# A change to a kernel

A Trainium2 kernel in raw Bass. Each change is traced through the code before it is run; then its result is given, and at the end why.

## The inputs

The reference program's inputs, by name, type and shape:

~~~text
L0_attn_x: float32 [8, 512, 128]
L0_attn_wq: float32 [128, 128]
L0_attn_bq: float32 [128]
L0_attn_wk: float32 [128, 128]
L0_attn_bk: float32 [128]
L0_attn_wv: float32 [128, 128]
L0_attn_bv: float32 [128]
L0_attn_wc: float32 [128, 128]
L0_attn_bc: float32 [128]
L0_ffn_router_w: float32 [8, 128]
L0_ffn_router_b: float32 [8]
L0_ffn_experts_inter: float32 [7, 128, 512]
L0_ffn_experts_out: float32 [7, 512, 128]
L1_attn_Wq: float32 [128, 128]
L1_attn_bq: float32 [128]
L1_attn_Wk: float32 [128, 128]
L1_attn_bk: float32 [128]
L1_attn_Wv: float32 [128, 128]
L1_attn_bv: float32 [128]
L1_attn_Wo: float32 [128, 128]
L1_attn_bo: float32 [128]
L1_ffn_signatures_raw: float32 [64, 128]
L1_ffn_knot_values: float32 [8]
L1_ffn_temperature: float32 [1]
L1_ffn_compress_w1: float32 [128, 32]
L1_ffn_compress_b1: float32 [32]
L1_ffn_compress_w2: float32 [32, 2]
L1_ffn_compress_b2: float32 [2]
L1_ffn_spline_w1: float32 [64, 2, 16]
L1_ffn_spline_b1: float32 [64, 16]
L1_ffn_spline_w2: float32 [64, 16, 1]
L1_ffn_spline_b2: float32 [64, 1]
L1_ffn_directions: float32 [64, 128]
L1_ffn_norm_gamma: float32 [128]
L1_ffn_norm_beta: float32 [128]
L1_ffn_output_scale: float32 [1]
L2_attn_Wq: float32 [128, 1024]
L2_attn_Wk: float32 [128, 1024]
L2_attn_Wv: float32 [128, 1024]
L2_attn_Wo: float32 [1024, 128]
L2_attn_bo: float32 [128]
L2_ffn_W: float32 [32, 128, 128]
L2_ffn_b: float32 [32, 128]
L2_ffn_ids: int32 [8]
L2_ffn_weights: float32 [8]
L3_attn_Wq: float32 [128, 128]
L3_attn_bq: float32 [128]
L3_attn_Wk: float32 [128, 128]
L3_attn_bk: float32 [128]
L3_attn_Wv: float32 [128, 128]
L3_attn_bv: float32 [128]
L3_ffn_gate_w: float32 [8, 128]
L3_ffn_w_up: float32 [8, 128, 512]
L3_ffn_w_down: float32 [8, 512, 128]
~~~

## The kernel

This version passes the check below. Parts that the changes do not touch are left out, as marked.

~~~python
from collections import namedtuple
from contextlib import ExitStack
import numpy as np
import concourse.bass as bass
import concourse.mybir as mybir
F32 = mybir.dt.float32
BF16 = mybir.dt.bfloat16
I32 = mybir.dt.int32
ALU = mybir.AluOpType
ACT = mybir.ActivationFunctionType
AX = mybir.AxisListType
P = 128
D = 128
B, L = 8, 512
TB = L // P
NT = B * TB
BT = 4
# ... lines 18 to 28 left out
    def free(self, ins):
        ins.then_inc(self.sem, 1)
        self.n += 1
# ... lines 32 to 35 left out
def semaphores(nc, names):
    for n in names.split():
        if n not in ALL_SEMS.made:
            ALL_SEMS.made[n] = ALL_SEMS.ctx.enter_context(nc.semaphore(n))
    return namedtuple("Semaphores", names)(*[ALL_SEMS.made[n] for n in names.split()])
# ... lines 41 to 46 left out
    def __init__(self, nc, ctx, G, s, tag, psum=None, n=1):
        sb = lambda name, shape, dt=F32: ctx.enter_context(nc.sbuf_tensor(f"{tag}_{name}", shape, dt))
        self.nc, self.G, self.s = nc, G, s
        self.n, self.tiles = n, n * TB
        self.xb = sb("xb", [P, self.tiles, D])
# ... lines 52 to 55 left out
        self.xn = sb("xn", [P, self.tiles, D])
# ... lines 57 to 69 left out
    def tile_statistics(self, dve, do, src, k=0):
        for t in range(k * TB, k * TB + TB):
            do.free(dve.bn_stats(self.stats[:, t, :], src[:, t, :]))
    def aggregate(self, dve, do, k=0):
# ... lines 74 to 79 left out
    def scale(self, dve, turn, src, dst, k=0):
        dve.wait_ge(self.s.rstd_ready, turn)
        for t in range(k * TB, k * TB + TB):
            dve.tensor_scalar(dst[:, t, :], src[:, t, :], self.mv[:, t, 0:1], self.rstd[:, t:t + 1],
                              ALU.subtract, ALU.mult).then_inc(self.s.xn_ready, 1)
# ... lines 85 to 105 left out
    sb = lambda n, shape, dt=F32: ctx.enter_context(nc.sbuf_tensor(n, shape, dt))
    G = Shared()
    G.x, G.minus_half = sb("x", [P, NT + TB, D]), sb("minus_half", [P, TB])
    G.ident, G.ident16 = sb("ident", [P, P]), sb("ident16", [P, P], BF16)
    G.WcT, G.bcomb = sb("WcT", [D, D]), sb("bcomb", [P, D])
    G.M, G.gateT = sb("M", [D, KINDS, D]), sb("gateT", [D, KINDS])
    G.route = sb("route", [D, KINDS + NCT + COMP_H])
    G.table = sb("table", [NCT, T_ALL])
    G.knots, G.inv_temp, G.out_scale = sb("knots", [P, KINDS]), sb("inv_temp", [P, 1]), sb("out_scale", [P, 1])
    G.cb1, G.cw2, G.cb2 = sb("cb1", [P, COMP_H]), sb("cw2", [P, 2, COMP_H]), sb("cb2", [P, 2])
    G.half_gamma, G.half_beta, G.desc = sb("half_gamma", [P, D]), sb("half_beta", [P, D]), sb("desc", [P, KINDS])
# ... lines 117 to 136 left out
            def _(act):
                load_linear(act)
                load_spline(act)
                load_segment(act)
                act.wait_ge(linear.gate_loaded, 16)
                act.wait_ge(segment.seg_loaded, 128)
# ... lines 143 to 158 left out
            def _(pe):
                pe.wait_ge(s.made, 1)
                turn_adapters(pe)
                multiply_linear(pe)
            @block.vector
            def _(dve):
                combine_adapters(dve)
                make_signatures(dve)
                copy_linear(dve)
# ... lines 168 to 174 left out
            def _(sp):
                for q in range(4):
                    sp.dma_start(out.rearrange("b (t p) d -> p (b t) d", p=P)[
                        :, q * NT // 4:(q + 1) * NT // 4, :],
                        G.x[:, q * NT // 4:(q + 1) * NT // 4, :]).then_inc(s.stored, 16)
                sp.wait_ge(s.stored, 64)
# ... lines 181 to 199 left out
        do = Chain(dve, s.sum_chain)
# ... lines 201 to 217 left out
        N = Norm(nc, ctx, G, s, tag, n=NB)
# ... lines 219 to 235 left out
                def _(pool):
                    N.gpsimd(pool)
                @block.scalar
                def _(act):
                    N.scalar(act)
# ... lines 241 to 270 left out
    E, I = up.shape[0], up.shape[1]
# ... lines 272 to 295 left out
    G.before = ctx.enter_context(nc.sbuf_tensor("before", [P, KINDS, KINDS], F32))
# ... lines 297 to 300 left out
        pool.affine_select(out=G.before[:], in_=G.before[:], compare_op=ALU.is_gt, fill=0.0, base=0,
                           pattern=[[1, KINDS], [-1, KINDS]], channel_multiplier=0
                           ).then_inc(s.before_made, 1)
# ... lines 304 to 309 left out
        sb = lambda n, shape, dt=F32: ctx.enter_context(nc.sbuf_tensor(f"{tag}_{n}", shape, dt))
# ... lines 311 to 313 left out
        N = Norm(nc, ctx, G, s, tag, [psT[:]], n=NB)
# ... lines 315 to 361 left out
                def _(pool):
                    N.gpsimd(pool)
                @block.scalar
                def _(act):
                    N.scalar(act)
                    act.wait_ge(s.shifted, 1)
                    act.activation(probs[:], probs[:], ACT.Exp).then_inc(s.exp_ready, 1)
# ... lines 369 to 386 left out
    sb = lambda n, shape, dt=F32: ctx.enter_context(nc.sbuf_tensor(n, shape, dt))
    G.routerT, G.router_b = sb("routerT", [D, KINDS]), sb("router_b", [P, KINDS])
    G.upto, G.ones = sb("upto", [P, P]), sb("ones", [P, P])
    G.batch_no = sb("batch_no", [P, NT])
# ... lines 391 to 397 left out
        pool.affine_select(out=G.upto[:], in_=G.ones[:], compare_op=ALU.is_ge, fill=0.0, base=0,
                           pattern=[[1, P]], channel_multiplier=-1).then_inc(s.upto_made, 1)
# ... lines 400 to 405 left out
    I = inp["L0_ffn_experts_inter"].shape[2]
# ... lines 407 to 409 left out
        sb = lambda n, shape, dt=F32: ctx.enter_context(nc.sbuf_tensor(f"{tag}_{n}", shape, dt))
# ... lines 411 to 454 left out
                    def _(pool):
                        N.gpsimd(pool)
                    @block.scalar
                    def _(act):
                        N.scalar(act)
                        act.wait_ge(s.xnT_ready, NB)
                        act.activation(xnT_all[:, bass.ds(b * (NB * L), NB * L)], N.xnT[:], ACT.Copy).then_inc(s.a_chain, 1)
                        act.wait_ge(s.shifted, 1)
                        act.activation(probs[:], probs[:], ACT.Exp).then_inc(s.exp_ready, 1)
# ... lines 464 to 546 left out
                    def _(sp):
                        for e in range(E):
                            sp.dma_start(weight[:, e, :], rows_dram[e, bass.ds(b * L, L)].partition_broadcast(P)
                                         ).then_inc(s.weights_here, 16)
                        sp.wait_ge(s.weights_here, 16 * E)
                    @block.scalar
                    def _(act):
                        act.activation(xm[:], xnT_all[:, bass.ds(b * L, L)], ACT.Copy).then_inc(s.x_here, 1)
                        act.wait_ge(s.hidden_used, E * C)
                        act.activation(sumT[:], sumT_ps[:], ACT.Copy).then_inc(s.sumT_ready, 1)
# ... lines 557 to 596 left out
    sb = lambda n, shape, dt=F32: ctx.enter_context(nc.sbuf_tensor(n, shape, dt))
    G.seg_w = {n: sb(f"seg_{n}", [D, D]) for n in ("wq", "wk", "wv", "wc")}
    G.seg_bq, G.seg_bk = sb("seg_bq", [D, 1]), sb("seg_bk", [D, 1])
    G.seg_bv, G.seg_bc = sb("seg_bv", [P, D]), sb("seg_bc", [P, D])
    G.seg_P = sb("seg_P", [P, SB, TB, P])
# ... lines 602 to 613 left out
def segment_attention(nc, G, tag):
    SEG = 32
    NS = L // SEG
    ST = P // SEG
    SCALE = float(np.float32(1.0) / np.sqrt(np.float32(8)))
    with ExitStack() as ctx:
        sb = lambda n, shape, dt=F32: ctx.enter_context(nc.sbuf_tensor(f"{tag}_{n}", shape, dt))
        pb = lambda n: [ctx.enter_context(nc.psum_tensor(f"{tag}_ps_{n}{j}", [P, 512], F32)) for j in range(SB)]
# ... lines 622 to 624 left out
        N = Norm(nc, ctx, G, s, tag, [x[:] for x in k_ps], n=SB)
# ... lines 626 to 628 left out
        pT = sb("pT", [P, SB, TB, SEG])
# ... lines 630 to 634 left out
        with nc.Fori(0, B // SB) as b:
            with nc.Block() as block:
                @block.vector
                def _(dve):
# ... lines 639 to 666 left out
                    for j in batches:
# ... lines 668 to 672 left out
                        for i in range(ST):
                            rows = slice(i * SEG, (i + 1) * SEG)
# ... lines 675 to 701 left out
                def _(pool):
                    N.gpsimd(pool)
# ... lines 704 to 766 left out
T_ALL = T_DIR + D
def spline_prepare(nc, own, G, inp):
# ... lines 769 to 787 left out
    def make(pool):
        pool.iota(G.desc[:], pattern=[[-1, KINDS]], base=KINDS, channel_multiplier=0,
                  allow_small_or_imprecise_dtypes=True).then_inc(s.desc_made, 1)
        pool.wait_ge(s.desc_made, 1)
    def signatures(dve):
        do = Chain(dve, s.sp_chain)
# ... lines 794 to 813 left out
def spline_ffn(nc, G, tag):
    NR = KINDS + NCT + COMP_H
    with ExitStack() as ctx:
        sb = lambda n, shape, dt=F32: ctx.enter_context(nc.sbuf_tensor(f"{tag}_{n}", shape, dt))
# ... lines 818 to 828 left out
                    def _(dve):
                        do = Chain(dve, s.v_chain)
                        N.vector(dve, do, b)
                        dve.wait_ge(s.xn_ready, WT)
                        do(dve.tensor_copy(xn_all[:, tiles, :], N.xn[:]))
                    @block.gpsimd
                    def _(pool):
                        N.gpsimd(pool)
                    @block.scalar
                    def _(act):
                        N.scalar(act)
                        for k in range(NB):
                            act.wait_ge(s.route_psum, k + 1)
                            act.activation(route[:, bass.ds(b * WT + k * TB, TB), :], r_ps[k % 2][:, :, 0:NR], ACT.Copy
                                           ).then_inc(s.a_chain, 1)
# ... lines 844 to 856 left out
        with ExitStack() as own:
            so = lambda n, shape, dt=F32: own.enter_context(nc.sbuf_tensor(f"{tag}_{n}", shape, dt))
# ... lines 859 to 928 left out
        with ExitStack() as own:
            so = lambda n, shape, dt=F32: own.enter_context(nc.sbuf_tensor(f"{tag}_{n}", shape, dt))
# ... lines 931 to 935 left out
            rows, xnb, cb = so("rows", [P, WT, T_ALL]), so("xnb", [P, WT, D]), so("cb", [P, WT, 2])
# ... lines 937 to 967 left out
                    def _(pool):
                        N.gpsimd(pool)
# ... lines 970 to 999 left out
H, W8 = 16, 8
LANE = 64
SHIFT = 6 * W8
PRODUCTS = (("h", "h"), ("h", "m"), ("m", "h"), ("h", "l"), ("l", "h"), ("m", "m"))
def narrow_prepare(nc, ctx, G, inp, k):
    sb = lambda n, shape, dt=F32: ctx.enter_context(nc.sbuf_tensor(f"n{k}_{n}", shape, dt))
    R = f"L{k}_attn_"
    G.nw = sb("w", [D, 3 * D])
    G.nb = sb("b", [P, 3 * D])
# ... lines 1009 to 1011 left out
        G.nwo, G.nbo = sb("wo", [D, D]), sb("bo", [P, D])
        G.rope = sb("rope", [P, 2, TB, W8 // 2])
        loads += [(G.nwo[:], inp[R + "Wo"]), (G.nbo[:], row_layout(inp[R + "bo"])), (G.rope[:], inp["rope"])]
    G.lanes = [sb(f"lanes{i}", [P, TB, 2 * H, LANE], BF16) for i in range(2)]
    G.v_pad = [sb(f"v_pad{i}", [P, TB, H, 32]) for i in range(2)]
# ... lines 1017 to 1020 left out
            def _(sp):
                for to, of in loads:
                    sp.dma_start(to, of).then_inc(s.nw_loaded, 16)
                sp.wait_ge(s.nw_loaded, 16 * len(loads))
            @block.gpsimd
            def _(pool):
                do = Chain(pool, s.lanes_cleared)
                do.free(pool.memset(G.v_pad[0][:], 0.0))
                do(pool.memset(G.v_pad[1][:], 0.0))
                for i in range(2):
                    do(pool.memset(G.v_pad[i][:, :, :, W8], 1.0))
            @block.vector
            def _(dve):
                do = Chain(dve, s.lanes_set)
                do.free(dve.memset(G.lanes[0][:], 0.0))
                do(dve.memset(G.lanes[1][:], 0.0))
                for i in range(2):
                    do(dve.memset(G.lanes[i][:, :, H:, SHIFT:SHIFT + 3], 1.0))
        clear(nc, s)
def narrow_attention(nc, G, k, tag):
    once = k == 1
    QH = 4
    LAG = 2
    PLAG = 2
    HEADS = BT * H
    PAIRS = HEADS // 2
    SCALE = float(np.float32(1.0) / np.sqrt(np.float32(W8)))
    UNITS = HEADS * TB
    NA = 2 if once else 3
    BY_DVE = 3
    NP = 4
    NL, NF = 3, 3
    with ExitStack() as ctx:
        sb = lambda n, shape, dt=F32: ctx.enter_context(nc.sbuf_tensor(f"{tag}_{n}", shape, dt))
        pb = lambda n, shape, dt=F32: ctx.enter_context(nc.psum_tensor(f"{tag}_ps_{n}", shape, dt))
# ... lines 1056 to 1060 left out
        sa = [pb(f"a{i}", [P, 512]) for i in range(NA)]
        st = [pb(f"t{i}", [P, 512]) for i in range(2)]
        lanesT_ps = pb("lanesT", [P, 2, L], BF16)
        shifted_ps = pb("shiftedT", [P, 2, L], BF16) if once else None
        o_ps, ot_ps = pb("o", [P, L]), pb("ot", [P, TB, P])
        ot_flat = ot_ps[:].rearrange("p t k -> p (t k)")
        N = Norm(nc, ctx, G, s, tag, [ot_flat])
# ... lines 1068 to 1071 left out
        neg_max = sb("neg_max", [P, UNITS])
        pT = sb("pT", [P, NP, L])
# ... lines 1074 to 1080 left out
        rows = [x[:].rearrange("p t h c -> p (t h) c") for x in G.lanes]
# ... lines 1082 to 1086 left out
        def norm_T(pe, j):
# ... lines 1088 to 1150 left out
        def copy_v(pool, do, j, buf):
            pool.wait_ge(s.qkv_added, TB * (j + 1))
            if j:
                pool.wait_ge(s.pv_done, TB * H * j)
            do(pool.tensor_copy(G.v_pad[buf][:, :, :, 0:W8], qkv[:, :, 2 * H:, :]))
            pool.engine_nop().then_inc(s.v_ready, 1)
# ... lines 1157 to 1165 left out
        def copy_xnT(act, j):
            act.wait_ge(s.xnT_psum, j + 1)
            if j:
                act.wait_ge(s.qkv_psum, TB * j)
            act.activation(N.xnT[:], ot_flat, ACT.Copy).then_inc(s.xnT_ready, 1)
        with nc.Block() as block:
            @block.tensor
            def _(pe):
                norm_T(pe, 0)
                for t in range(TB):
                    qkv_product(pe, 0, t, True)
# ... lines 1177 to 1189 left out
            def _(pool):
                do = Chain(pool, s.p_chain)
                reciprocal_std(pool, 0)
                copy_v(pool, do, 0, 0)
                copy_high(pool, do, 0, 0, 0)
                copy_high(pool, do, 0, 0, 1)
            @block.scalar
            def _(act):
                copy_xnT(act, 0)
        clear(nc, s)
        with nc.Fori(0, B // BT) as b:
            tiles_of = lambda j: bass.ds(b * (BT * TB) + j * TB, TB)
            with nc.Block() as block:
                @block.tensor
                def _(pe):
                    def lanes_T(g):
                        if g:
                            pe.wait_ge(s.lanesT_ready, g)
                        j, pair = divmod(g, H // 2)
# ... lines 1209 to 1220 left out
                    def scores(n):
# ... lines 1222 to 1238 left out
                    def by_keys(n):
                        h, kt = divmod(n, TB)
# ... lines 1241 to 1254 left out
                    def product(n):
                        h, kt = divmod(n, TB)
# ... lines 1257 to 1261 left out
                        at = 32 * (h % QH)
# ... lines 1263 to 1281 left out
                    def output(j):
# ... lines 1283 to 1327 left out
                def _(dve):
# ... lines 1329 to 1336 left out
                    def maximum(n):
                        dve.wait_ge(s.score_psum, n + 1)
                        dve.tensor_reduce(neg_max[:, n:n + 1], sa[n % NA][:], AX.X, ALU.max, negate=True
                                          ).then_inc(s.max_ready, 1)
# ... lines 1341 to 1348 left out
                    def divide(q):
# ... lines 1350 to 1353 left out
                        at = q % (H // QH) * QH
# ... lines 1355 to 1358 left out
                    def add_to_x(j):
# ... lines 1360 to 1414 left out
                def _(pool):
                    do = Chain(pool, s.p_chain)
                    def normalise_first(h):
# ... lines 1418 to 1421 left out
                        pool.engine_nop().then_inc(s.rest_ready, 1)
                    for h in range(HEADS):
# ... lines 1424 to 1432 left out
                        if once:
                            pool.wait_ge(s.max_ready, TB * (h + 1))
                            part = lambda i: G.lanes[j % 2][:, :, r, SHIFT + i]
# ... lines 1436 to 1440 left out
                            pool.wait_ge(s.p_chain, do.n)
                            pool.engine_nop().then_inc(s.shift_ready, 1)
# ... lines 1443 to 1445 left out
                def _(act):
# ... lines 1447 to 1451 left out
                    def first_exp(n):
                        act.wait_ge(s.max_ready, n + 1)
                        if n >= NF * TB:
                            act.wait_ge(s.keys_psum, TB * (n // TB - NF + 1))
                        act.activation(first[:, n // TB % NF, n % TB, :], sa[n % NA][:], ACT.Exp,
                                       bias=neg_max[:, n:n + 1], accum_out=sum1[:, n:n + 1]).then_inc(s.first_ready, 1)
                    def probs(n):
                        act.wait_ge(s.keys_psum, n + 1)
                        if n >= NP:
                            act.wait_ge(s.pv_done, n - NP + 1)
                        act.activation(pT[:, n % NP, :], st[n % 2][:], ACT.Exp).then_inc(s.probs_ready, 1)
                    def copy_sums(q):
                        act.wait_ge(s.pv_done, TB * QH * (q + 1))
                        if q:
                            act.wait_ge(s.sumsT_psum, q)
                        act.activation(oT[:], o_ps[:], ACT.Copy).then_inc(s.sums_ready, 1)
                    def copy_heads(j):
# ... lines 1469 to 1471 left out
                        act.activation(aoT[:], ot_flat, ACT.Copy).then_inc(s.aoT_ready, 1)
                    if once:
                        copy_shifted(0)
                    else:
                        for i in range(LAG * TB):
                            first_exp(i)
                    for h in range(HEADS):
                        j, r = divmod(h, H)
                        for i in range(TB):
                            probs(TB * h + i)
                            if not once and h + LAG < HEADS:
                                first_exp(TB * (h + LAG) + i)
                            if i == PLAG - 1 and h % QH == 0 and h:
                                copy_sums(h // QH - 1)
                            if i == 2 and once and h + 1 < HEADS:
                                copy_shifted(h + 1)
                        if once and j and r == 1:
                            copy_heads(j - 1)
                        if r == 3:
                            copy_xnT(act, j)
                    copy_sums(HEADS // QH - 1)
                    if once:
# ... lines 1494 to 1510 stand in the diff
                for n, w in G.ww.items():
                    sp.dma_start(w[:], inp["L2_attn_" + n]).then_inc(s.ww_loaded, 16)
                sp.dma_start(G.wwo[:], inp["L2_attn_Wo"].rearrange("(c p) d -> p c d", p=P)).then_inc(s.ww_loaded, 16)
                sp.dma_start(G.wbo[:], row_layout(inp["L2_attn_bo"])).then_inc(s.ww_loaded, 16)
# ... lines 1515 to 1544 stand in the diff
        o_ps = [pb(f"o{i}", [P, 512]) for i in range(2)]
        acc_ps, misc = pb("acc", [P, 512]), pb("misc", [P, 512])
# ... lines 1547 to 1554 stand in the diff
            if j:
                act.wait_ge(s.k_psum, PB * j)
                act.wait_ge(s.v_psum, 2 * TB * j)
            act.activation(xnT[buf][:], misc[:], ACT.Copy).then_inc(s.xnT_ready, 1)
        def v_product(pe, n, buf):
            t, half = n % (2 * TB) // 2, n % 2
            pe.matmul(misc[:], xnT[buf][:, t * P:(t + 1) * P], G.ww["Wv"][:, half * 512:(half + 1) * 512],
                      start=True, stop=True).then_inc(s.v_psum, 1)
# ... lines 1563 to 1569 stand in the diff
            @block.tensor
            def _(pe):
                N.tensor(pe)
                pe.wait_ge(s.xnT_ready, 1)
                for n in range(2 * TB):
                    if n:
                        pe.wait_ge(s.v_copied, n)
                    v_product(pe, n, 0)
            @block.vector
            def _(dve):
                do = Chain(dve, s.v_chain)
                do(dve.tensor_copy(N.xb[:], G.x[:, 0:TB, :]))
                N.tile_statistics(dve, do, N.xb)
                N.aggregate(dve, do)
                N.scale(dve, 1, N.xb, N.xn)
                for n in range(2 * TB):
                    copy_v(dve, n, 0)
            @block.gpsimd
            def _(pool):
                N.gpsimd(pool)
            @block.scalar
            def _(act):
                copy_xnT(act, 0, 0)
# ... lines 1593 to 1656 stand in the diff
                        if j and pair == 0:
                            pe.wait_ge(s.out_ready, j)
                        pe.matmul(acc_ps[:], G.wwo[:, pair, :], pairT[:, g % 2, :], start=(pair == 0),
# ... lines 1660 to 1711 stand in the diff
                def _(dve):
# ... lines 1713 to 1733 stand in the diff
                        dve.wait_ge(s.outT_psum, j + 1)
# ... lines 1735 to 1809 stand in the diff
                    def copy_out(j):
                        act.wait_ge(s.acc_done, PB * (j + 1))
# ... lines 1812 to 1837 stand in the diff
ALL = ("ffn0", "attn0", "ffn0", "ffn1", "attn1", "ffn1", "ffn2", "attn2", "ffn2", "ffn3", "attn3", "ffn3")
def program(nc, inp, out, stages=ALL):
    with ExitStack() as ctx:
        ALL_SEMS.ctx, ALL_SEMS.made = ctx, {}
        G = setup(nc, ctx, inp)
        for n, stage in enumerate(stages):
            tag = f"s{n}"
            if stage == "ffn0":
                capacity_experts_ffn(nc, G, inp, tag)
            elif stage == "attn0":
                segment_attention(nc, G, tag)
            elif stage == "ffn1":
                spline_ffn(nc, G, tag)
            elif stage in ("attn1", "attn3"):
# ... lines 1852 to 1890 left out
~~~

## The check

Each version is built for the chip and then run in the instruction-level simulator with its race detector on. The run must end, and the outputs must be finite and agree with the reference within bounds. A version can fail by a data race, a semaphore race, a deadlock, NaN or inf, wrong values, a read of memory that it has not written, or a refusal by the build. The simulator fills memory that was never written with NaN and refuses most reads of bytes that still belong to an earlier tile.

## Change 1, to the kernel above

~~~diff
--- before.py
+++ after.py
@@ -1494,17 +1494,17 @@
                         copy_heads(BT - 1)
             clear(nc, s)
 WH = 64
-PLACE_ROW = 64
+NS = 2
 def wide_prepare(nc, ctx, G, inp):
     sb = lambda n, shape, dt=F32: ctx.enter_context(nc.sbuf_tensor(f"w_{n}", shape, dt))
     I = H * WH
     G.ww = {n: sb(n, [D, I]) for n in ("Wq", "Wk", "Wv")}
     G.wwo, G.wbo = sb("wo", [P, I // P, D]), sb("bo", [P, D])
-    G.q_side = [sb(f"q_side{i}", [P, L]) for i in range(4)]
-    G.k_side = [sb(f"k_side{i}", [P, L]) for i in range(4)]
-    G.hide = sb("hide", [P, P], BF16)
+    G.alibi = sb("alibi", [P, H, L])
+    slopes = (np.float32(1.0) / np.float32((2.0 ** 8) ** (1.0 / H)) ** np.arange(1, H + 1, dtype=np.float32))
     with ExitStack() as own:
-        s = semaphores(nc, "ww_loaded sides_ready")
+        s = semaphores(nc, "ww_loaded distance_ready alibi_ready")
+        distance = own.enter_context(nc.sbuf_tensor("w_distance", [P, L], F32))
         with nc.Block() as block:
             @block.sync
             def _(sp):
@@ -1515,30 +1515,32 @@
                 sp.wait_ge(s.ww_loaded, 80)
             @block.gpsimd
             def _(pool):
-                do = Chain(pool, s.sides_ready)
-                for t in G.q_side + G.k_side:
-                    do.free(pool.memset(t[:], 0.0))
-                do(pool.memset(G.hide[:], 0.0))
-                for t in G.k_side:
-                    do(pool.iota(t[PLACE_ROW:PLACE_ROW + 1, :], pattern=[[1, L]], base=0, channel_multiplier=0,
-                                 allow_small_or_imprecise_dtypes=True))
-                do(pool.affine_select(out=G.hide[:], in_=G.hide[:], compare_op=ALU.is_ge, fill=-1e30, base=0,
-                                      pattern=[[-1, P]], channel_multiplier=1))
+                do = Chain(pool, s.distance_ready)
+                do(pool.iota(distance[:], pattern=[[-1, L]], base=(TB - 1) * P, channel_multiplier=1,
+                             allow_small_or_imprecise_dtypes=True))
+                do(pool.affine_select(out=distance[:], in_=distance[:], compare_op=ALU.is_ge, fill=-1e30,
+                                      base=(TB - 1) * P, pattern=[[-1, L]], channel_multiplier=1))
+            @block.vector
+            def _(dve):
+                dve.wait_ge(s.distance_ready, 2)
+                for h in range(H):
+                    dve.tensor_scalar(G.alibi[:, h, :], distance[:], float(slopes[h]), None, ALU.mult
+                                      ).then_inc(s.alibi_ready, 1)
+                dve.wait_ge(s.alibi_ready, H)
         clear(nc, s)
 def wide_attention(nc, G, tag):
     SCALE = float(WH) ** -0.5
-    slopes = (np.float32(1.0) / np.float32((2.0 ** 8) ** (1.0 / H)) ** np.arange(1, H + 1, dtype=np.float32))
     LAG = 2
-    HEADS, PAIRS, PB = BT * H, BT * H // 2, H // 2
-    UNITS = HEADS * TB
-    NS = 4
-    NF, NP = 3, 3
-    V_PERIODS = (6, 8, 10, 12)
+    PB = H // 2
+    PAIRS = BT * PB
+    PU = 2 * TB
+    UNITS = PAIRS * PU
+    NF, NP = 3, 8
     with ExitStack() as ctx:
         sb = lambda n, shape, dt=F32: ctx.enter_context(nc.sbuf_tensor(f"{tag}_{n}", shape, dt))
         pb = lambda n, shape, dt=F32: ctx.enter_context(nc.psum_tensor(f"{tag}_ps_{n}", shape, dt))
         s = semaphores(nc, "v_chain p_chain var_ready rstd_ready xn_ready xnT_psum xnT_ready v_psum v_copied q_psum "
-                       "q_ready k_psum k_ready slope_set score_psum max_ready first_ready normal_ready keys_psum "
+                       "q_ready k_psum k_ready score_psum max_ready first_ready inverse_ready normal_ready keys_psum "
                        "probs_ready pv_done pair_ready acc_done out_ready outT_psum x_added")
         sa = [pb(f"a{i}", [P, 512]) for i in range(2)]
         st = [pb(f"t{i}", [P, 512]) for i in range(2)]
@@ -1547,8 +1549,10 @@
         N = Norm(nc, ctx, G, s, tag, [misc[:]])
         xnT = [N.xnT, sb("xnT1", [P, L])]
         vw = [sb(f"v{i}", [P, TB, H * WH]) for i in range(2)]
-        neg_max, total, rec = sb("neg_max", [P, UNITS]), sb("total", [P, UNITS]), sb("rec", [P, HEADS, TB])
-        e, pT = sb("e", [P, NF, TB, L]), sb("pT", [P, NP, L])
+        q_side = [sb(f"q_side{i}", [P, L]) for i in range(NS)]
+        k_side = [sb(f"k_side{i}", [P, L]) for i in range(NS)]
+        neg_max, total, rec = sb("neg_max", [P, UNITS]), sb("total", [P, UNITS]), sb("rec", [P, UNITS])
+        e, pT = sb("e", [P, NF, PU, L]), sb("pT", [P, NP, L])
         pairT, outT, t1 = sb("pairT", [P, 2, L]), sb("outT", [D, L]), sb("t1", [P, TB, D])
         def copy_xnT(act, j, buf):
             act.wait_ge(s.xnT_psum, j + 1)
@@ -1563,7 +1567,7 @@
         def copy_v(dve, n, buf):
             dve.wait_ge(s.v_psum, n + 1)
             if n >= 2 * TB:
-                dve.wait_ge(s.pv_done, TB * H * (n // (2 * TB)))
+                dve.wait_ge(s.pv_done, PU * PB * (n // (2 * TB)))
             t, half = n % (2 * TB) // 2, n % 2
             dve.tensor_copy(vw[buf][:, t, half * 512:(half + 1) * 512], misc[:]).then_inc(s.v_copied, 1)
         with nc.Block() as block:
@@ -1593,64 +1597,66 @@
         clear(nc, s)
         with nc.Fori(0, B // BT) as b:
             tiles_of = lambda j: bass.ds(b * (BT * TB) + j * TB, TB)
+            width = lambda t: (t + 1) * P
             with nc.Block() as block:
                 @block.tensor
                 def _(pe):
                     def project_q(g):
                         j, pair = divmod(g, PB)
-                        h = 2 * g
+                        jp, r = divmod(g - LAG - 2, PB)
                         if g:
-                            pe.wait_ge(s.k_ready, h)
-                        period = h - 3
-                        jp, r = divmod(period - 1, H)
-                        if r == 2 and jp > 0:
-                            pe.wait_ge(s.x_added, jp)
-                        if r == 4:
-                            pe.wait_ge(s.xnT_ready, jp + 1)
-                        if r in V_PERIODS:
-                            pe.wait_ge(s.v_copied, 2 * TB * jp + 2 * V_PERIODS.index(r) + 2)
-                        if j:
+                            pe.wait_ge(s.k_ready, g)
+                        if g >= LAG + 2:
+                            if r == 1 and jp:
+                                pe.wait_ge(s.x_added, jp)
+                            if r == 3:
+                                pe.wait_ge(s.xnT_ready, jp + 1)
+                            if r >= 4:
+                                pe.wait_ge(s.v_copied, 2 * TB * jp + 2 * (r - 4) + 2)
+                        if j and pair == 0:
                             pe.wait_ge(s.xnT_ready, j)
                         pe.matmul(misc[:], G.ww["Wq"][:, pair * P:(pair + 1) * P], xnT[j % 2][:], start=True, stop=True
                                   ).then_inc(s.q_psum, 1)
                     def project_k(g):
-                        pe.wait_ge(s.q_ready, 2 * g + 2)
                         j, pair = divmod(g, PB)
+                        pe.wait_ge(s.q_ready, g + 1)
                         pe.matmul(misc[:], G.ww["Wk"][:, pair * P:(pair + 1) * P], xnT[j % 2][:], start=True, stop=True
                                   ).then_inc(s.k_psum, 1)
-                    def scores(n):
-                        h, t = divmod(n, TB)
-                        pe.wait_ge(s.q_ready, h + 1)
-                        pe.wait_ge(s.k_ready, h + 1)
-                        pe.wait_ge(s.slope_set, h + 1)
-                        if n >= 2:
-                            pe.wait_ge(s.first_ready, n - 1)
-                        now, w = slice(t * P, (t + 1) * P), (t + 1) * P
-                        pe.matmul(sa[n % 2][:, 0:w], G.q_side[h % NS][:, now], G.k_side[h % NS][:, 0:w],
-                                  start=True, stop=False)
-                        pe.matmul(sa[n % 2][:, now], G.ident16[:], G.hide[:], start=False, stop=True
-                                  ).then_inc(s.score_psum, 1)
-                    def by_keys(n):
-                        h, kt = divmod(n, TB)
-                        pe.wait_ge(s.normal_ready, TB * (h + 1))
-                        if n >= 2:
-                            pe.wait_ge(s.probs_ready, n - 1)
-                        for t in range(kt, TB):
-                            last = pe.transpose(st[n % 2][:, t * P:(t + 1) * P], e[:, h % NF, t, kt * P:(kt + 1) * P],
-                                                G.ident[:])
-                        last.then_inc(s.keys_psum, 1)
-                    def product(n):
-                        h, kt = divmod(n, TB)
-                        pe.wait_ge(s.probs_ready, n + 1)
-                        g = h // 2
-                        if g >= 2 and h % 2 == 0 and kt == 0:
+                    def scores(g, t):
+                        pe.wait_ge(s.q_ready, g + 1)
+                        pe.wait_ge(s.k_ready, g + 1)
+                        for a in range(2):
+                            n = PU * g + 2 * t + a
+                            if n >= 2:
+                                pe.wait_ge(s.max_ready, n - 1)
+                            rows = slice(a * WH, (a + 1) * WH)
+                            pe.matmul(sa[a][:, 0:width(t)], q_side[g % NS][rows, t * P:(t + 1) * P],
+                                      k_side[g % NS][rows, 0:width(t)], start=True, stop=True
+                                      ).then_inc(s.score_psum, 1)
+                    def by_keys(g, kt):
+                        if kt == 0:
+                            pe.wait_ge(s.normal_ready, PU * (g + 1))
+                        for a in range(2):
+                            n = PU * g + 2 * kt + a
+                            if n >= 2:
+                                pe.wait_ge(s.probs_ready, n - 1)
+                            for t in range(kt, TB):
+                                last = pe.transpose(st[a][:, t * P:(t + 1) * P], e[:, g % NF, 2 * t + a, kt * P:(kt + 1) * P],
+                                                    G.ident[:])
+                            last.then_inc(s.keys_psum, 1)
+                    def products(g, kt):
+                        j, pair = divmod(g, PB)
+                        pe.wait_ge(s.probs_ready, PU * g + 2 * kt + 2)
+                        if g >= 2 and kt == 0:
                             pe.wait_ge(s.pair_ready, g - 1)
-                        if n and n % (TB * H) == 0:
-                            pe.wait_ge(s.v_copied, 2 * TB * (h // H))
-                        on, at = slice(kt * P, L), WH * (h % 2)
-                        c = (h % H) * WH
-                        pe.matmul(o_ps[g % 2][at:at + WH, on], vw[h // H % 2][:, kt, c:c + WH], pT[:, n % NP, on],
-                                  start=(kt == 0), stop=(kt == TB - 1)).then_inc(s.pv_done, 1)
+                        if j and pair == 0 and kt == 0:
+                            pe.wait_ge(s.v_copied, 2 * TB * j)
+                        on = slice(kt * P, L)
+                        for a in range(2):
+                            c = (2 * pair + a) * WH
+                            pe.matmul(o_ps[g % 2][a * WH:(a + 1) * WH, on], vw[j % 2][:, kt, c:c + WH],
+                                      pT[:, (PU * g + 2 * kt + a) % NP, on],
+                                      start=(kt == 0), stop=(kt == TB - 1)).then_inc(s.pv_done, 1)
                     def output(g):
                         pe.wait_ge(s.pair_ready, g + 1)
                         j, pair = divmod(g, PB)
@@ -1660,52 +1666,54 @@
                                   stop=(pair == PB - 1)).then_inc(s.acc_done, 1)
                     def out_T(j):
                         pe.wait_ge(s.out_ready, j + 1)
-                        pe.wait_ge(s.k_ready, min(HEADS, H * (j + 1) + 4))
+                        if j + 1 < BT:
+                            pe.wait_ge(s.k_ready, PB * (j + 1) + LAG + 3)
+                        else:
+                            pe.wait_ge(s.v_copied, 2 * TB * BT)
                         for t in range(TB):
                             last = pe.transpose(misc[:, t * P:(t + 1) * P], outT[:, t * P:(t + 1) * P], G.ident[:])
                         last.then_inc(s.outT_psum, 1)
                     def norm_T(j):
                         pe.wait_ge(s.xn_ready, TB * (j + 1))
-                        pe.wait_ge(s.k_ready, H * j + 8)
+                        pe.wait_ge(s.k_ready, PB * j + 3 + LAG + 2)
                         for t in range(TB):
                             last = pe.transpose(misc[:, t * P:(t + 1) * P], N.xn[:, t, :], G.ident[:])
                         last.then_inc(s.xnT_psum, 1)
-                    project_q(0)
-                    project_k(0)
-                    for i in range(TB):
-                        scores(i)
-                    project_q(1)
-                    project_k(1)
-                    for i in range(TB, LAG * TB):
-                        scores(i)
-                    for h in range(HEADS):
-                        j, r = divmod(h, H)
-                        n = TB * h
+                    for g in range(LAG + 1):
+                        project_q(g)
+                        project_k(g)
+                        if g < LAG:
+                            for t in range(TB):
+                                scores(g, t)
+                    for g in range(PAIRS):
+                        j, r = divmod(g, PB)
                         for i in range(TB):
-                            by_keys(n + i)
-                            if h + LAG < HEADS:
-                                scores(n + LAG * TB + i)
-                            if n + i:
-                                product(n + i - 1)
-                            if i == 0 and h % 2 == 1 and (h + 3) // 2 < PAIRS:
-                                project_q((h + 3) // 2)
-                            if i == 2 and h % 2 == 1 and (h + 3) // 2 < PAIRS:
-                                project_k((h + 3) // 2)
-                            if i == 1 and h % 2 == 1 and h > 1:
-                                output((h - 3) // 2)
-                            if r in V_PERIODS and i in (0, 2):
-                                v = 2 * V_PERIODS.index(r) + i // 2
-                                if i:
-                                    pe.wait_ge(s.v_copied, 2 * TB * j + v)
+                            by_keys(g, i)
+                            if g + LAG < PAIRS:
+                                scores(g + LAG, i)
+                            if i:
+                                products(g, i - 1)
+                            elif g:
+                                products(g - 1, TB - 1)
+                            if i == 0 and g + LAG + 1 < PAIRS:
+                                project_q(g + LAG + 1)
+                            if i == 1 and g + LAG + 1 < PAIRS:
+                                project_k(g + LAG + 1)
+                            if i == 2 and g:
+                                output(g - 1)
+                            if i == 2 and r == 1 and j:
+                                out_T(j - 1)
+                            if i == 2 and r == 3:
+                                norm_T(j)
+                            if i >= 2 and r >= 4:
+                                v = 2 * TB * j + 2 * (r - 4) + i - 2
+                                if i == 2:
+                                    pe.wait_ge(s.xnT_ready, j + 1)
+                                    pe.wait_ge(s.k_ready, min(PAIRS, g + LAG + 2))
                                 else:
-                                    pe.wait_ge(s.k_ready, min(HEADS, H * j + r + 4 - r % 2))
-                                    pe.wait_ge(s.xnT_ready, j + 1)
-                                v_product(pe, 2 * TB * j + v, (j + 1) % 2)
-                        if j and r == 2:
-                            out_T(j - 1)
-                        if r == 4:
-                            norm_T(j)
-                    product(UNITS - 1)
+                                    pe.wait_ge(s.v_copied, v)
+                                v_product(pe, v, (j + 1) % 2)
+                    products(PAIRS - 1, TB - 1)
                     output(PAIRS - 1)
                     out_T(BT - 1)
                 @block.vector
@@ -1713,21 +1721,29 @@
                     do = Chain(dve, s.v_chain)
                     def copy_k(g):
                         dve.wait_ge(s.k_psum, g + 1)
-                        for i in range(2):
-                            h = 2 * g + i
-                            if h >= NS:
-                                dve.wait_ge(s.score_psum, TB * (h - NS + 1))
-                            dve.tensor_copy(G.k_side[h % NS][0:WH, :], misc[i * WH:(i + 1) * WH, :]).then_inc(s.k_ready, 1)
-                    def maximum(n):
-                        dve.wait_ge(s.score_psum, n + 1)
-                        dve.tensor_reduce(neg_max[:, n:n + 1], sa[n % 2][:, 0:(n % TB + 1) * P], AX.X, ALU.max,
-                                          negate=True).then_inc(s.max_ready, 1)
-                    def normalise_probs(h):
-                        dve.wait_ge(s.first_ready, TB * (h + 1))
-                        do(dve.reciprocal(rec[:, h, :], total[:, TB * h:TB * h + TB]))
-                        for t in range(TB):
-                            part = e[:, h % NF, t, 0:(t + 1) * P]
-                            dve.tensor_scalar(part, part, rec[:, h, t:t + 1], None, ALU.mult).then_inc(s.normal_ready, 1)
+                        if g >= NS:
+                            dve.wait_ge(s.score_psum, PU * (g - NS + 1))
+                        dve.tensor_copy(k_side[g % NS][:], misc[:]).then_inc(s.k_ready, 1)
+                    def bias_and_maximum(g, t):
+                        if g >= NF and t == 0:
+                            dve.wait_ge(s.keys_psum, PU * (g - NF + 1))
+                        for a in range(2):
+                            n = PU * g + 2 * t + a
+                            h = 2 * (g % PB) + a
+                            dve.wait_ge(s.score_psum, n + 1)
+                            dve.tensor_tensor_reduce(e[:, g % NF, 2 * t + a, 0:width(t)], sa[a][:, 0:width(t)],
+                                                     G.alibi[:, h, (TB - 1 - t) * P:L], -1.0, 3e38, ALU.add, ALU.min,
+                                                     neg_max[:, n:n + 1]).then_inc(s.max_ready, 1)
+                    def invert(g):
+                        dve.wait_ge(s.first_ready, PU * (g + 1))
+                        n = PU * g
+                        dve.reciprocal(rec[:, n:n + PU], total[:, n:n + PU]).then_inc(s.inverse_ready, 1)
+                        dve.wait_ge(s.inverse_ready, g + 1)
+                    def normalise_probs(g, t):
+                        for a in range(2):
+                            n = PU * g + 2 * t + a
+                            part = e[:, g % NF, 2 * t + a, 0:width(t)]
+                            dve.tensor_scalar(part, part, rec[:, n:n + 1], None, ALU.mult).then_inc(s.normal_ready, 1)
                     def add_to_x(j):
                         x = G.x[:, tiles_of(j), :]
                         do(dve.tensor_tensor(t1[:], x, G.wbo[:].unsqueeze(1).to_broadcast([P, TB, D]), ALU.add))
@@ -1735,75 +1751,67 @@
                         dve.tensor_tensor(x, misc[:].rearrange("p (t d) -> p t d", d=D), t1[:], ALU.add
                                           ).then_inc(s.x_added, 1)
                         dve.wait_ge(s.x_added, j + 1)
-                    copy_k(0)
-                    for i in range(TB):
-                        maximum(i)
-                    copy_k(1)
-                    for i in range(TB, LAG * TB):
-                        maximum(i)
-                    normalise_probs(0)
-                    for h in range(HEADS):
-                        j, r = divmod(h, H)
-                        if h + 1 < HEADS:
-                            normalise_probs(h + 1)
+                    for g in range(LAG + 1):
+                        copy_k(g)
+                        if g < LAG:
+                            for t in range(TB):
+                                bias_and_maximum(g, t)
+                    invert(0)
+                    for t in range(TB):
+                        normalise_probs(0, t)
+                    for g in range(PAIRS):
+                        j, r = divmod(g, PB)
                         for i in range(TB):
-                            if h + LAG < HEADS:
-                                maximum(TB * (h + LAG) + i)
-                            if i == 2 and h % 2 == 1 and (h + 3) // 2 < PAIRS:
-                                copy_k((h + 3) // 2)
-                            if r == 0 and i == 1:
+                            if g + LAG < PAIRS:
+                                bias_and_maximum(g + LAG, i)
+                            if g + 1 < PAIRS:
+                                if i == 0:
+                                    invert(g + 1)
+                                normalise_probs(g + 1, i)
+                            if i == 1 and g + LAG + 1 < PAIRS:
+                                copy_k(g + LAG + 1)
+                            if i == 2 and r == 1 and j:
+                                add_to_x(j - 1)
+                            if i >= 2 and r >= 4:
+                                copy_v(dve, 2 * TB * j + 2 * (r - 4) + i - 2, (j + 1) % 2)
+                            if i == 3 and r == 1:
                                 do(dve.tensor_copy(N.xb[:], G.x[:, tiles_of(j + 1), :]))
-                            if r == 0 and i == 3:
                                 N.tile_statistics(dve, do, N.xb)
-                            if r == 1 and i == 3:
+                            if i == 0 and r == 2:
                                 N.aggregate(dve, do)
-                            if r in V_PERIODS and i in (0, 2):
-                                copy_v(dve, 2 * TB * j + 2 * V_PERIODS.index(r) + i // 2, (j + 1) % 2)
-                        if r == 3:
-                            if j:
-                                dve.wait_ge(s.xnT_psum, j)
-                            N.scale(dve, j + 1, N.xb, N.xn)
-                        if j and r == 2:
-                            add_to_x(j - 1)
+                            if i == 2 and r == 2:
+                                if j:
+                                    dve.wait_ge(s.xnT_psum, j)
+                                N.scale(dve, j + 1, N.xb, N.xn)
                     add_to_x(BT - 1)
                 @block.gpsimd
                 def _(pool):
-                    do = Chain(pool, s.p_chain)
-                    for h in range(HEADS):
-                        j, r = divmod(h, H)
-                        if r == 5:
-                            N.gpsimd(pool, j + 1)
-                            pool.wait_ge(s.rstd_ready, j + 1)
-                        if h >= NS:
-                            pool.wait_ge(s.score_psum, TB * (h - NS + 1))
-                        do(pool.memset(G.q_side[h % NS][PLACE_ROW:PLACE_ROW + 1, :], -float(slopes[r])))
-                        pool.engine_nop().then_inc(s.slope_set, 1)
+                    for j in range(BT):
+                        N.gpsimd(pool, j + 1)
                 @block.scalar
                 def _(act):
                     def copy_q(g):
                         act.wait_ge(s.q_psum, g + 1)
-                        for i in range(2):
-                            h = 2 * g + i
-                            if h >= NS:
-                                act.wait_ge(s.score_psum, TB * (h - NS + 1))
-                            act.activation(G.q_side[h % NS][0:WH, :], misc[i * WH:(i + 1) * WH, :], ACT.Copy,
-                                           scale=SCALE).then_inc(s.q_ready, 1)
-                    def exps(n):
-                        h, t = divmod(n, TB)
-                        act.wait_ge(s.max_ready, n + 1)
-                        if h >= NF:
-                            act.wait_ge(s.keys_psum, TB * (h - NF + 1))
-                        w = (t + 1) * P
-                        act.activation(e[:, h % NF, t, 0:w], sa[n % 2][:, 0:w], ACT.Exp, bias=neg_max[:, n:n + 1],
-                                       accum_out=total[:, n:n + 1]).then_inc(s.first_ready, 1)
-                    def copy_probs(n):
-                        act.wait_ge(s.keys_psum, n + 1)
-                        if n >= NP:
-                            act.wait_ge(s.pv_done, n - NP + 1)
-                        on = slice(n % TB * P, L)
-                        act.activation(pT[:, n % NP, on], st[n % 2][:, on], ACT.Copy).then_inc(s.probs_ready, 1)
+                        if g >= NS:
+                            act.wait_ge(s.score_psum, PU * (g - NS + 1))
+                        act.activation(q_side[g % NS][:], misc[:], ACT.Copy, scale=SCALE).then_inc(s.q_ready, 1)
+                    def exps(g, t):
+                        for a in range(2):
+                            n = PU * g + 2 * t + a
+                            act.wait_ge(s.max_ready, n + 1)
+                            part = e[:, g % NF, 2 * t + a, 0:width(t)]
+                            act.activation(part, part, ACT.Exp, bias=neg_max[:, n:n + 1], scale=-1.0,
+                                           accum_out=total[:, n:n + 1]).then_inc(s.first_ready, 1)
+                    def copy_probs(g, kt):
+                        for a in range(2):
+                            n = PU * g + 2 * kt + a
+                            act.wait_ge(s.keys_psum, n + 1)
+                            if n >= NP:
+                                act.wait_ge(s.pv_done, n - NP + 1)
+                            on = slice(kt * P, L)
+                            act.activation(pT[:, n % NP, on], st[a][:, on], ACT.Copy).then_inc(s.probs_ready, 1)
                     def copy_pair(g):
-                        act.wait_ge(s.pv_done, TB * 2 * (g + 1))
+                        act.wait_ge(s.pv_done, PU * (g + 1))
                         if g >= 2:
                             act.wait_ge(s.acc_done, g - 1)
                         act.activation(pairT[:, g % 2, :], o_ps[g % 2][:], ACT.Copy).then_inc(s.pair_ready, 1)
@@ -1812,26 +1820,25 @@
                         if j:
                             act.wait_ge(s.outT_psum, j)
                         act.activation(outT[:], acc_ps[:], ACT.Copy).then_inc(s.out_ready, 1)
-                    copy_q(0)
-                    for i in range(TB):
-                        exps(i)
-                    copy_q(1)
-                    for i in range(TB, LAG * TB):
-                        exps(i)
-                    for h in range(HEADS):
-                        j, r = divmod(h, H)
+                    for g in range(LAG + 1):
+                        copy_q(g)
+                        if g < LAG:
+                            for t in range(TB):
+                                exps(g, t)
+                    for g in range(PAIRS):
+                        j, r = divmod(g, PB)
                         for i in range(TB):
-                            copy_probs(TB * h + i)
-                            if h + LAG < HEADS:
-                                exps(TB * (h + LAG) + i)
-                            if i == 0 and h % 2 == 1 and (h + 3) // 2 < PAIRS:
-                                copy_q((h + 3) // 2)
-                            if i == 1 and h % 2 == 0 and h:
-                                copy_pair(h // 2 - 1)
-                        if j and r == 1:
-                            copy_out(j - 1)
-                        if r == 4:
-                            copy_xnT(act, j, (j + 1) % 2)
+                            copy_probs(g, i)
+                            if g + LAG < PAIRS:
+                                exps(g + LAG, i)
+                            if i == 0 and g + LAG + 1 < PAIRS:
+                                copy_q(g + LAG + 1)
+                            if i == 1 and g:
+                                copy_pair(g - 1)
+                            if i == 2 and r == 0 and j:
+                                copy_out(j - 1)
+                            if i == 2 and r == 3:
+                                copy_xnT(act, j, (j + 1) % 2)
                     copy_pair(PAIRS - 1)
                     copy_out(BT - 1)
             clear(nc, s)
~~~

### Trace

1. Diff, in order.
   - Prepare: `q_side`, `k_side` and `hide` leave G. `G.alibi` [P,16,512], temporary `distance` and semaphores `distance_ready`, `alibi_ready` arrive.
   - Constants: PB=8, PAIRS=32, PU=8, UNITS=256, NF=3, NP=8, NS=2.
   - Buffers: local `q_side`, `k_side`, and larger `e`, `pT`, `rec`.
   - `copy_v`: the `pv_done` count becomes `PU * PB * ...`.
   - PE: bodies and schedule go by pairs; banks `sa`, `st`, `o_ps`, `misc`, `acc_ps`.
   - DVE: `tensor_tensor_reduce`, `invert`, and new places for the norm, `copy_k`, `copy_v` and `add_to_x`.
   - Pool: only the norms remain. ACT: pairwise copies, exps in place.

2. Bias values. `distance[p,c] = 384 - c + p`. For tile t the slice starts at (3-t)*128, so local column c gives 128t + p - c, query minus key. The old row gave -slope*key, equal up to a per-query constant that softmax drops. `affine_select` keeps values >= 0; slope * -1e30 reaches at least 3.9e27 in size, finite. Pool writes both steps through the chain and `dve.wait_ge(s.distance_ready, 2)` precedes the reads; DVE ends on `alibi_ready` H. All 512 columns of each head are written.

3. Reduce operands. Is the sign right? With scale -1 and `ALU.min`, `e` holds -(score+bias) and `neg_max` its minimum, which is -max. The exp with `scale=-1.0` and that bias gives exp(x-max), masked entries 0. One input is PSUM, the other SBUF, within the one-PSUM-input limit of the Trainium skill's PSUM page. This is consistent.

4. `sa` and scores. Unit n uses `sa[a]`, with `max_ready` >= n-1 covering unit n-2. n=2 waits 1; n=255 waits 254. The exp no longer reads `sa`, so the DVE wait suffices. Heads contract rows 0:64 and 64:128 of both operands alike, each into its own bank, so row tiles do not meet in one bank here.

5. Side buffers with NS=2. `copy_q(2)` waits `score_psum` 8, met by the prologue's scores(0). In period g, `copy_q(g+3)` waits PU*(g+2), so pairs through g+1 are scored; scores(g+2) uses the other slot. g=28 gives pair 31 and count 240. `copy_k` has the same arithmetic. No cycle appears: the counts were finished in earlier periods.

6. `e`, `total`, `rec`. Writing pair 3 waits `keys_psum` 8; pair 31 waits 232. Exps wait `max_ready` n+1, `invert` waits `first_ready` PU*(g+1) and then its own `inverse_ready`, and transposes wait `normal_ready` PU*(g+1). Each in-place handover is waited for.

7. `st`, `pT`, `o_ps`. Transposes of n wait `probs_ready` n-1, which frees bank a. `pT` slot n%8 waits `pv_done` n-7. Products wait `probs_ready` PU*g+2*kt+2. The two open accumulation groups in `o_ps` are on partitions 0:64 and 64:128, different quadrants, so a start clears only its own bits. `pair_ready` g-1 frees the `o_ps` slot.

8. Norm path. Batch j: xb at r=1, aggregate and scale at r=2, `norm_T` at r=3 waiting `k_ready` 8j+7, exactly what project_k(g+3) at g=8j+3 yields. For j=3 this is 31. `copy_xnT` then fills `(j+1)%2`, ready before project_q for the next batch at r=5. `copy_out(j-1)` at r=0, i=2 needs `acc_done` 8j, issued in PE's i=2 of that period; its inputs are ready by ACT's i=1.

9. `misc` in the steady state. Who protects the previous v product? In period g=5 (r=5), project_q(8) computes r=4 from divmod(8-4,8) and waits `v_copied` 2, covering v=0,1 of period 4. Then `project_k` waits `q_ready`, and the v product at i=2 waits `k_ready` 9. At i=3 it waits `v_copied` v. Closed while a project_q is issued.

10. `misc` at the end. Project_q needs `g + LAG + 1 < PAIRS`, so g=28 is its last period. Does anything replace its `v_copied` wait for g=29,30,31, where r=5,6,7 still issue v products?
    - g=29, i=2, v=26: waits `xnT_ready` 4 and `k_ready` min(32,33)=32. Before it, scores(31,1) and (31,2) wait on maxima that DVE issues after copy_v(25). DVE's queue is strict FIFO by the skill's TensorE page, so this indirect route gives some protection.
    - g=30, i=2, v=28: waits `xnT_ready` 4 and `k_ready` 32, both already met. The previous writer of `misc` is v=27 in period 29, read by DVE `copy_v(27)`.

11. Follow every other PE wait before v=28 for an order after copy_v(27). DVE period 29, i=3 runs `bias_and_maximum(31,3)`, `normalise_probs(30,3)`, then `copy_v(27)`. PE's by_keys(30,0) waits `normal_ready` 248, satisfied by the normalisation before that copy. The `probs_ready` waits come from ACT copies fed by PE. Scores for pair 32 are not issued. Products wait `probs_ready`, and output(29) waits `pair_ready` 30, also ACT work. None needs copy_v(27), invert(31) or anything later on DVE.

12. Does the preceding v product itself help? v=27 waited `v_copied` 27, meaning only through v=26. So v=28 can write the whole `misc` bank while DVE still reads v=27. Both touch 512 columns on 128 partitions: an overwrite before read, and by the Trainium skill's PSUM page a bank collision if simultaneous. The same hole recurs at g=31: v=30 waits `k_ready` 32 again, while copy_v(29) follows normalise_probs(31,3), the last thing by_keys(31,0) waits for.

13. Remaining uses. `out_T(3)` waits `v_copied` 32, closing after v=31; earlier `out_T(j)` waits `k_ready` 8(j+1)+5, matching project_k(g+3) in period 8(j+1)+1. `copy_v` waits `pv_done` 64*(n//8), so the older vw content has been used. Space cannot be totalled: `alibi` adds 32 KiB, `e` 24, `pT` 10, against about 8 released; left-out allocations prevent a sum.

14. Forecast: no value error or cycle emerges, and the build is the only earlier stop, unproved. The unordered PE write and DVE read of `misc` at g=30 exists in the dependencies whatever the timing, so a race detector should report it.

Verdict before the run: it fails with a data race (chance of passing: 8 in 100).

### Result

The version failed with a data race.

~~~text
PsumBankConflict: PSUM bank conflict (core 0): PE WRITE(s7_ps_misc) and the earlier DVE READ(s7_ps_misc) both use PSUM bank 7, partitions 0-31, and nothing orders them: the earlier instruction is DVE instruction #3833 and engine PE is only synchronized with DVE instructions through #3832.
Prior Instruction I-13498 : DVE TensorCopy wait:S[pv_done]>=192 out=[dt.float32@s7_v0_set+1536:[[4096, 128], [1, 512]]] in=[dt.float32@s7_ps_misc_set:[[512, 128], [1, 512]]]  update:S[v_copied]++1
Current Instruction I-12245 :  PE Matmult wait:S[k_ready]>=32 out=[dt.float32@s7_ps_misc_set:[[512, 128], [1, 512]]] in=[dt.float32@w_Wv_set:[[1024, 128], [1, 512]], dt.float32@s7_xnT_set+256:[[512, 128], [1, 128]]] start_tensor_calc=True stop_tensor_calc=True tile_size=(128, 128) tile_position=(0, 0)  update:S[v_psum]++1
~~~

## Trying a fix

Steps 10 to 12 name this fault. The PE write waiting `k_ready` 32 is v=28 (`xnT` offset 256, t=2); DVE #3833, writing `v0` offset 1536 after `pv_done` 192, is `copy_v(27)`. The `i == 2` product needs `v_copied` v, here and at v=30.

~~~diff
--- before.py
+++ after.py
@@ -1711,5 +1711,5 @@
                                     pe.wait_ge(s.xnT_ready, j + 1)
                                     pe.wait_ge(s.k_ready, min(PAIRS, g + LAG + 2))
-                                else:
+                                if v:
                                     pe.wait_ge(s.v_copied, v)
                                 v_product(pe, v, (j + 1) % 2)
~~~

Every v product but the first now follows the copy of its predecessor, so v=28 and v=30 can no longer overtake the DVE read of `misc`. The awaited copy stands one period earlier on DVE and depends only on work PE has already issued, so no cycle arises. No memory is added. What remains is a fault the stop hid: the second loop turn, the last output, or final values resting partly on left-out lines. Chance of passing: 88 in 100.

The patched version passed the check.

The run confirms that the added `v_copied` wait cures the fault within this check; the patched version was not run on a chip. It gives up no part of the change. Up to g=29 the new wait repeats an order already held, so it adds one only at g=30 and g=31. "The awaited copy stands one period earlier on DVE" is false at r=4 with j above 0: `copy_v(8 * j - 1)` ran five periods earlier.

## Why change 1 failed

Conflicting PE and DVE accesses to one PSUM bank in the same 32-partition quadrant need an order, and the message finds none. In the earlier kernel the last batch's k waits of 60, 62 and 64, at r = 8, 10 and 12, each belonged to a fresh projection, so its cap never bit. A chip can lose v=27's data or raise `PSUM_COLLISION`, depending on timing (not run).

The trace in hindsight. The forecast was right, and steps 10 to 12 decided it; they hold.

One detail is false: step 1 calls `rec` larger, but it goes from [P, HEADS, TB] to [P, UNITS], 256 values per partition in both versions. Nothing in the forecast rests on it.

The result settles that the build accepts the version, the space doubt of step 13 included. Step 10 left g=29 at "some protection": scores(31, 1) waits `max_ready` 249, whose maximum follows `copy_v(25)`, so that period was ordered, and the first report is indeed v=28. The second gap, v=30 at g=31, was not reached by the failing run; the patched version waits `v_copied` 30 there.

To carry over. When the reuse of a shared buffer, here a PSUM bank, is guarded through another producer's wait, check the trips after that producer's last issue, especially where `min(...)` caps the awaited count.
